# A change to a kernel

A Trainium2 kernel in raw Bass for eight cores. Each change is traced through the code before it is run; then its result is given, and at the end why.

## The inputs

From the reference program:

~~~python
kernel_name = 'mk_adaln_d1_jaxref_r8_c58ec4'
~~~

The reference program's inputs, by name, type and shape, before any split over the cores:

~~~text
L0_attn_x: float32 [8, 512, 128]
L0_attn_wq: float32 [1024, 128]
L0_attn_wk: float32 [1024, 128]
L0_attn_wv: float32 [1024, 128]
L0_attn_wo: float32 [128, 1024]
L0_ffn_g_shared: float32 [128]
L0_ffn_W1_s: float32 [2, 128, 512]
L0_ffn_b1_s: float32 [2, 512]
L0_ffn_W2_s: float32 [2, 512, 128]
L0_ffn_b2_s: float32 [2, 128]
L0_ffn_g_routed: float32 [128]
L0_ffn_W1_r: float32 [8, 128, 512]
L0_ffn_b1_r: float32 [8, 512]
L0_ffn_W2_r: float32 [8, 512, 128]
L0_ffn_b2_r: float32 [8, 128]
L0_ffn_centroids: float32 [128, 8]
L0_c: float32 [8, 128]
L0_wmod: float32 [128, 768]
~~~

## The kernel

This version passes the check below. Parts that the changes do not touch are left out, as marked.

~~~python
from contextlib import ExitStack
import concourse.bass as bass
from concourse import mybir
F32 = mybir.dt.float32
F32R = mybir.dt.float32r
ACT = mybir.ActivationFunctionType
ALU = mybir.AluOpType
AX = mybir.AxisListType
CORES = 8
P = 128
SEQ, C = 512, 128
CHUNKS, DH = 16, 64
PAIRS = CHUNKS // 2
GT = SEQ // CHUNKS
NPOS = GT * CHUNKS
GROUPS = SEQ // GT
QUADS, GQ = SEQ // P, P // GT
IT = NPOS // P
KQ = GQ * IT
TILES = QUADS * KQ
E_S, E_R, HID = 2, 8, 512
E = E_S + E_R
HT = HID // P
TOPK = 2
EPS_LN = 1e-5
EPS_RMS = float(2.0 ** -23)
EULER = 2.718281828459045
RING_S, RING_T, RING_P = 3, 2, 6
RING_H, RING_G, RING_Y, RING_W = 2, 4, 5, 2
EARLY = 7
T_LAG = 5
QK_AT, V_AT, Y_AT = (0, 3, 8, 11), (6, 14), (13, 15, 15, 15)
QK_OUT, QK_LO, V_OUT = 0, 1, 0
PV_AT = (13, 13, 13, 13, 17, 17, 17, 17)
O_AT = 18
TAIL, LAST_TAIL = 32, 77
LAST_PV, LAST_O, LAST_Y = (70, 73), 73, 75
LAST = 97
HALF_SEQ = SEQ // 2
E_HALVED = 6
HALF_TWO = (0, HALF_SEQ)
UNITS = ([(e, h, t, HALF_SEQ) for t in HALF_TWO for e in range(E_HALVED) for h in range(HT)]
         + [(e, h, 0, SEQ) for e in range(E_HALVED, E - 1) for h in range(HT)]
         + [(E - 1, h, t, HALF_SEQ) for t in HALF_TWO for h in range(HT)])
NU, NA = len(UNITS), E_HALVED * HT
MOD_AT, MOD_STEP, WARM, KEEP_WARM = 3, 2, 8, 5
SPLIT_PLAN = ((9, 33), (34, 38), (39, 43), (44, 45), (46, 48), (49, 51), (52, 53), (54, 56), (68, 73), (82, 83), (84, 88))
SPLIT_SLOTS = [k for first, last in SPLIT_PLAN for k in range(first, last)]
COPY_BEHIND = (1, 2, 5)
FIRST_V_AT = (1, 2)
A_AT = (66, 67, 69, 70, 70, 74, 74, 77, 78, 78, 78, 79, 79, 80, 81, 81, 82, 82, 82, 82, 85, 85, 87, 89, 90, 90, 91, 91, 94, 94,
        94, 95, 96)
ROUTE_STEP = 13
W2_LAG, END = 4, 9
GATES_AT = 31
SUMS = 1 + E_R
SUM_AT = (34, 48, 51, 52, 53, 56, 63, 65, 69, 74)
BACK_AT = 70
def end_of(n):
    e = min(n + 1, E - 1)
    return max(u for u in range(NU) if UNITS[u][0] == e and (n != SUMS - 1 or UNITS[u][2] == 0))
def sum_of(e):
    return max(0, e - E_S + 1)
def chain(eng, sem):
    seen = [0]
    def link(ins):
        seen[0] += 1
        ins.then_inc(sem, 1)
        eng.wait_ge(sem, seen[0])
    return link
def program(nc, dram):
    with ExitStack() as ctx:
        sem = lambda name: ctx.enter_context(nc.semaphore(name))
        sb = lambda name, shape, dt=F32: ctx.enter_context(nc.sbuf_tensor("t_" + name, shape, dt))
        psum = lambda name: ctx.enter_context(nc.psum_tensor(name, [P, 512], F32))
        ident, lower = sb("ident", [P, P]), sb("lower", [P, E_R, E_R])
        x, hT, hTq = sb("x", [P, QUADS, C]), sb("hT", [P, QUADS, P]), sb("hTq", [P, QUADS, P])
        mod = sb("mod", [P, 4, C])
        modT = sb("modT", [P, 3])
        unH, unL = sb("unH", [P, SEQ], F32R), sb("unL", [P, SEQ], F32R)
        wq, wk, wv, wo = (sb(name, [P, CHUNKS * DH]) for name in ("wq", "wk", "wv", "wo"))
        raw = sb("raw", [P, RING_W, 2, HID])
        b1, b2T, cent, g2 = sb("b1", [P, E * HT]), sb("b2T", [P, E]), sb("cent", [P, E_R]), sb("g2", [P, 2])
        b2s = sb("b2s", [P, 1])
        centH, centL = sb("centH", [P, E_R], F32R), sb("centL", [P, E_R], F32R)
        w_early = {name: sb("e" + name, [P, EARLY, HID], F32R) for name in ("w1H", "w1L", "w2H", "w2L")}
        cT, ec, sc = sb("cT", [P, 1]), sb("ec", [P, 1]), sb("sc", [P, 1])
        wmod = raw[:].rearrange("p r k n -> p (r k n)")[:, 0:6 * C]
        stats, mv, rstd = sb("stats", [P, 6]), sb("mv", [P, QUADS, 2]), sb("rstd", [P, QUADS])
        sign, signT = sb("sign", [P, 2, C]), sb("signT", [P, 1])
        Q, KH, KL = (sb(name, [P, 2, GQ, NPOS], F32R) for name in ("Q", "KH", "KL"))
        V = sb("V", [P, 2, GQ, IT, DH])
        prob = sb("prob", [P, RING_P, NPOS])
        PT = sb("PT", [P, GQ, IT, NPOS])
        O = sb("O", [P, PAIRS, P])
        nmax, den, rden = (sb(name, [P, RING_P]) for name in ("nmax", "den", "rden"))
        xq, uq, unq, gu = (sb(name, [P, C]) for name in ("xq", "uq", "unq", "gu"))
        sq, scB = unq, gu
        mv2, rstd2, ms, rr, inv = sb("mv2", [P, 2]), sb("rstd2", [P, 1]), sb("ms", [P, 1]), sb("rr", [P, 1]), sb("inv", [P, 1])
        euler, minus_half = sb("euler", [P, E_R]), sb("minus_half", [P, 1])
        neg_logit, score = sb("neg_logit", [P, QUADS, E_R]), sb("score", [P, QUADS, E_R])
        total, rank, gate = sb("total", [P, 1]), sb("rank", [P, E_R]), sb("gate", [P, QUADS, E_R])
        higher, same = sb("higher", [P, E_R, E_R]), sb("same", [P, E_R, E_R])
        gT = sb("gT", [P, SEQ])
        gates = nc.dram_tensor("gates", (E_R, SEQ), F32, kind="Internal").ap()
        GH, GL = KH[:, 1], KL[:, 1]
        acc = PT[:, 3, 3, :]
        def part(n):
            return PT[:, n // IT, n % IT, :]
        w_late = (Q[:, 0], KH[:, 0], KL[:, 0])
        W_PARTS = ("w1H", "w1L", "w2H", "w2L")
        def weights(name, e):
            return w_early[name][:, e, :] if e < EARLY else w_late[e - EARLY][:, W_PARTS.index(name), :]
        bank_s = [psum("bank_s%d" % i) for i in range(RING_S)]
        bank_t = [psum("bank_t%d" % i) for i in range(RING_T)]
        bank_o, bank_qkv, bank_yu = psum("bank_o"), psum("bank_qkv"), psum("bank_yu")
        VW = IT * DH
        ps_y, ps_u = bank_yu[:, 0:C], bank_yu[:, C:2 * C]
        first_k, first_q = (bank_s[0], bank_s[1], bank_s[2], bank_qkv), (bank_yu, bank_o)
        first_v = (bank_t[1][:, 0:VW], bank_t[1][:, VW:2 * VW], bank_o[:, 0:VW], bank_o[:, VW:2 * VW])
        ps_mod, ps_modT, ps_z = bank_yu, bank_t[1][:, 0:2], bank_t[0]
        bank_h, bank_y = (bank_s[0], bank_s[1]), (bank_t[0], bank_t[1], bank_o, bank_s[2], bank_qkv)
        bank_x, bank_back = bank_yu, (bank_yu, bank_t[0])
        c_loaded, small_loaded = sem("c_loaded"), sem("small_loaded")
        wmod_loaded = [sem("wmod_loaded%d" % i) for i in range(2)]
        x_loaded = [sem("x_loaded%d" % q) for q in range(QUADS)]
        wk_loaded = [sem("wk_loaded%d" % i) for i in range(2)]
        wq_loaded, hq_ready, wv_loaded, wo_loaded = sem("wq_loaded"), sem("hq_ready"), sem("wv_loaded"), sem("wo_loaded")
        expert_loaded = [sem("expert_loaded%d" % i) for i in range(RING_W)]
        const_ready, exp_c, silu_ready, modT_done, modT_ready, mod_done, mod_out, wo_ready = map(sem, (
            "const_ready", "exp_c", "silu_ready", "modT_done", "modT_ready", "mod_done", "mod_out", "wo_ready"))
        mv_ready, rstd_ready, z_ready, zT_done, h_ready = map(sem, (
            "mv_ready", "rstd_ready", "z_ready", "zT_done", "h_ready"))
        first_k_done, qk_done, part_hi, part_lo, k_copied, v_done, v_ready = map(sem, (
            "first_k_done", "qk_done", "part_hi", "part_lo", "k_copied", "v_done", "v_ready"))
        s_done, max_done, exp_done, rden_done, p_scaled, t_done, t_out, pv_done, o_dve, o_act, y_done = map(sem, (
            "s_done", "max_done", "exp_done", "rden_done", "p_scaled", "t_done", "t_out", "pv_done", "o_dve", "o_act",
            "y_done"))
        x_new, mv2_ready, rstd2_ready, u_ready, ms_ready, rr_ready, un_ready, x_out = map(sem, (
            "x_new", "mv2_ready", "rstd2_ready", "u_ready", "ms_ready", "rr_ready", "un_ready", "x_out"))
        unT_done, un_hi, un_lo, logit_done, logit_out, score_exp, cent_ready = map(sem, (
            "unT_done", "un_hi", "un_lo", "logit_done", "logit_out", "score_exp", "cent_ready"))
        w_split, h_done, g_ready, g_hi, g_lo, w2_done, y_gated, acc_done = map(sem, (
            "w_split", "h_done", "g_ready", "g_hi", "g_lo", "w2_done", "y_gated", "acc_done"))
        gate_ready, gT_done, gT_out, gate_out, back_done, res_ready, stored = map(sem, (
            "gate_ready", "gT_done", "gT_out", "gate_out", "back_done", "res_ready", "stored"))
        gates_stored, gate_loaded = sem("gates_stored"), [sem("gate_loaded%d" % i) for i in range(2)]
        dve_chain, pool_chain = sem("dve_chain"), sem("pool_chain")
        HALF = (slice(0, DH), slice(DH, P))
        def wait(eng, s, count):
            if count > 0:
                eng.wait_ge(s, count)
        def by_group(rows, bank):
            return bank[rows, :].rearrange("p (c g t) -> p c g t", c=4, g=GQ)
        def into_groups(buf, rows, par, half, odd):
            v = buf[rows, par, :, :].rearrange("p g (c o t) -> p o c g t", o=2, t=GT)
            return v[:, odd, 4 * half:4 * half + 4]
        def o_half(m, p, odd):
            slot = (2 * p + m) % GQ
            return (O[HALF[odd], :, slot * GT:(slot + 1) * GT],
                    bank_o[HALF[m], :].rearrange("p (c o t) -> p o c t", o=2, t=GT)[:, odd])
        def qk_bank(quad, f):
            return first_q[f - 2] if quad == 0 else bank_qkv
        def v_bank(quad, slot):
            return first_v[slot] if quad == 0 else bank_qkv[:, slot % 2 * VW:(slot % 2 + 1) * VW]
        def tail_quad(k, offset):
            if k == LAST_TAIL + offset:
                return QUADS - 1
            q, r = divmod(k - TAIL - offset, KQ)
            return q if r == 0 and 0 <= q < QUADS - 1 else None
        def out_pair(k):
            if k == LAST_O:
                return GROUPS // 2 - 1
            p, r = divmod(k - O_AT, 8)
            return p if r == 0 and 0 <= p < GROUPS // 2 - 1 else None
        def units_at(k):
            return [u for u, at in enumerate(A_AT) if at == k]
        def y_bank(s, t0):
            return bank_y[(s + (s == SUMS - 1 and t0 > 0)) % RING_Y]
        def g_buffer(u):
            return prob[:, (TILES + u % RING_G) % RING_P, 0:UNITS[u][3]]
        LATE_UNITS = range(len(A_AT), NU + END)
        def pe_qk(pe, quad, f):
            w, half = (wk, wq)[f // 2], f % 2
            if quad == 0:
                pe.wait_ge(wq_loaded, 16)
            else:
                if quad > 1 or f > 1:
                    pe.wait_ge(v_ready, GQ * quad + f - f % 2)
                if f % 2:
                    pe.wait_ge(part_lo, 2 * (4 * quad + f))
            pe.wait_ge(*((h_ready, quad + 1) if f < 2 else (hq_ready, quad + 1)))
            for c in range(4):
                pair = 4 * half + c
                mm = pe.matmul(qk_bank(quad, f)[:, c * P:(c + 1) * P], w[:, pair * P:(pair + 1) * P], (hT, hTq)[f // 2][:, quad, :],
                               start=True, stop=True)
            mm.then_inc(qk_done, 1)
        def pe_first_k(pe, n):
            half, odd = divmod(n, 2)
            if odd == 0:
                pe.wait_ge(wk_loaded[half], 16)
            pe.wait_ge(h_ready, 1)
            for c in range(4):
                chunk = 2 * (4 * half + c) + odd
                for m in range(2):
                    mm = pe.matmul(first_k[n][HALF[m], c * P:(c + 1) * P], wk[:, chunk * DH:(chunk + 1) * DH],
                                   hT[:, 0, :], start=True, stop=True, tile_position=(0, m * DH))
            mm.then_inc(first_k_done, 1)
        def pe_v(pe, quad, slot):
            if quad == 0 and slot == 0:
                pe.wait_ge(wv_loaded, 16)
            if quad == 0 and slot == 2:
                pe.wait_ge(part_lo, 8)
            if quad and slot % 2 == 0:
                pe.wait_ge(part_lo, 2 * (4 * quad + slot) + 4)
            rows = wv[:].rearrange("p (a c d) -> p c a d", c=4, d=DH)
            for c in range(4):
                mm = pe.matmul(v_bank(quad, slot)[c * GT:(c + 1) * GT, :], hT[:, quad, slot * GT:(slot + 1) * GT],
                               rows[:, c], start=True, stop=True, tile_position=(0, c * GT))
            mm.then_inc(v_done, 1)
        def pe_score(pe, k):
            if k < TILES:
# ... lines 223 to 232 left out
                for part in (KH, KL):
                    mm = pe.matmul(bank_s[k % RING_S][:], Q[:, par, slot, i * P:(i + 1) * P], part[:, par, slot, :],
                                   start=(part is KH), stop=(part is KL))
                mm.then_inc(s_done, 1)
        def pe_turn(pe, k):
            kt = k - T_LAG
            if 0 <= kt < TILES:
                if kt == 0:
                    pe.wait_ge(h_ready, QUADS)
                if kt == 1:
                    pe.wait_ge(v_ready, 2)
                pe.wait_ge(p_scaled, kt + 1)
                wait(pe, t_out, kt - RING_T + 1)
                for a in range(IT):
                    mm = pe.transpose(bank_t[kt % RING_T][:, a * P:(a + 1) * P],
                                      prob[:, kt % RING_P, a * P:(a + 1) * P], ident[:])
                mm.then_inc(t_done, 1)
        def pe_values(pe, k):
            quad, kq = divmod(k, KQ)
            if quad + 1 < QUADS and kq in V_AT:
                for slot in range(2):
                    pe_v(pe, quad + 1, 2 * V_AT.index(kq) + slot)
        def pe_products(pe, k):
            for j, at in enumerate(PV_AT):
                p, r = divmod(k - at, 8)
                if r == 0 and 0 <= p < GROUPS // 2 - 1:
                    pe_pv(pe, p, j)
                if k == LAST_PV[j // IT]:
                    pe_pv(pe, GROUPS // 2 - 1, j)
        def pe_project(pe, k):
            quad, kq = divmod(k, KQ)
            if quad + 1 < QUADS and kq in QK_AT:
                pe_qk(pe, quad + 1, QK_AT.index(kq))
        def pe_out(pe, k):
            quad, kq = k // KQ - 1, k % KQ
            last = k == LAST_Y
            if last:
                quad = QUADS - 1
            elif not (kq in Y_AT and 0 <= quad < QUADS - 1):
                return
            if last or kq == Y_AT[0]:
# ... lines 274 to 277 left out
            for c in range(PAIRS):
                if last or kq == Y_AT[c // 2]:
                    mm = pe.matmul(ps_y, O[:, c, :], wo[:, c * C:(c + 1) * C], start=(c == 0), stop=(c == PAIRS - 1),
                                   skip_group_check=True)
            if last or kq == Y_AT[-1]:
                mm.then_inc(y_done, 1)
        def pe_tail(pe, k):
            quad = tail_quad(k, 6)
            if quad is not None:
                pe.wait_ge(un_ready, quad + 1)
                wait(pe, logit_out, quad)
                pe.transpose(ps_u, unq[:], ident[:]).then_inc(unT_done, 1)
            quad = tail_quad(k, 9)
            if quad is not None:
# ... lines 292 to 295 left out
                for n, (un, ce) in enumerate(((unH, centH), (unL, centH), (unH, centL))):
                    mm = pe.matmul(ps_u[:, 0:E_R], un[:, cols], ce[:], start=(n == 0), stop=(n == 2),
                                   skip_group_check=True)
                mm.then_inc(logit_done, 1)
        def pe_slot(pe, k):
            pe_score(pe, k)
            pe_values(pe, k)
            pe_turn(pe, k)
            pe_products(pe, k)
            pe_tail(pe, k)
            pe_project(pe, k)
            pe_out(pe, k)
            for u in units_at(k):
                pe_unit(pe, u)
        def pe_pv(pe, p, j):
# ... lines 311 to 318 left out
            for m in range(2):
                g = 2 * p + m
                mm = pe.matmul(bank_o[HALF[m], cols], V[:, (g // GQ) % 2, g % GQ, a, :], PT[:, g % GQ, a, cols],
                               start=(a == 0), stop=(a == IT - 1), tile_position=(0, m * DH), skip_group_check=True)
            if j == 7:
                mm.then_inc(pv_done, 1)
        def pe_unit(pe, u):
            if u < NU:
# ... lines 327 to 332 left out
                if u == NA:
                    pe.wait_ge(un_lo, QUADS)
                wait(pe, g_ready, u - RING_H + 1)
                for n_pass, (w, un) in enumerate((("w1H", unH), ("w1H", unL), ("w1L", unH))):
                    mm = pe.matmul(bank_h[u % RING_H][:, 0:n], weights(w, e)[:, h * P:(h + 1) * P], un[:, t0:t0 + n],
                                   start=(n_pass == 0), stop=(n_pass == 2))
                mm.then_inc(h_done, 1)
                if u == GATES_AT:
                    pe.wait_ge(gate_ready, QUADS)
                    for q in range(QUADS):
                        mm = pe.transpose(bank_x[0:E_R, q * P:(q + 1) * P], gate[:, q, :], ident[:])
                    mm.then_inc(gT_done, 1)
            v = u - W2_LAG
            if 0 <= v < NU:
# ... lines 347 to 362 left out
                for n_pass, (w, g) in enumerate((("w2H", GH), ("w2H", GL), ("w2L", GH))):
                    mm = pe.matmul(y_bank(s, t0)[:, t0:t0 + n], weights(w, e)[:, h * P:(h + 1) * P],
                                   g[:, v % RING_G, 0:n], start=bool(first and n_pass == 0),
                                   stop=bool(closes and n_pass == 2), skip_group_check=True)
                mm.then_inc(w2_done, 1)
        def back_at(q):
            return bank_back[q // 2][:, q % 2 * P:(q % 2 + 1) * P]
        def pe_back(pe, half):
            if half == 0:
                pe.wait_ge(gT_out, 1)
                pe.wait_ge(acc_done, E_R - 2)
                pe.wait_ge(y_gated, SUMS - 1)
            for n, rows in enumerate((acc, part(SUMS - 2), part(SUMS - 1))):
                if n == 2:
                    pe.wait_ge(y_gated, SUMS + half)
                for q in range(2 * half, 2 * half + 2):
                    mm = pe.matmul(back_at(q), rows[:, q * P:(q + 1) * P], ident[:], start=(n == 0 and q % 2 == 0),
                                   stop=(n == 2), is_transpose=True, skip_group_check=True)
            mm.then_inc(back_done, 1)
        def act_qk(act, quad, f):
            for odd in range(2):
                act.wait_ge(qk_done, 4 * quad + f - 1)
                act.activation(into_groups((KH, Q)[f // 2], HALF[0], quad % 2, f % 2, odd),
                               by_group(HALF[odd], qk_bank(quad, f)), ACT.Copy).then_inc(part_hi, 1)
        def act_score(act, k):
            if k < TILES:
                act.wait_ge(max_done, k + 1)
                wait(act, t_done, k - RING_P + 1)
                r = k % RING_P
                act.activation(prob[:, r, :], bank_s[k % RING_S][:], ACT.Exp, bias=nmax[:, r:r + 1],
                               accum_out=den[:, r:r + 1]).then_inc(exp_done, 1)
        def act_project(act, k):
            quad, kq = divmod(k - QK_OUT, KQ)
            if 0 <= quad and quad + 1 < QUADS and kq in QK_AT:
                act_qk(act, quad + 1, QK_AT.index(kq))
        def act_turn(act, k):
            kt = k - T_LAG
            if 0 <= kt < TILES:
                g, i = divmod(kt, IT)
                act.wait_ge(t_done, kt + 1)
                if i == 0:
                    wait(act, pv_done, g // 2 - 1)
                act.activation(PT[:, g % GQ, :, i * P:(i + 1) * P],
                               bank_t[kt % RING_T][:].rearrange("p (a q) -> p a q", a=IT), ACT.Copy).then_inc(t_out, 1)
        def act_out(act, k):
            p = out_pair(k)
            if p is not None:
                act.wait_ge(pv_done, p + 1)
                wait(act, y_done, p // 2)
                for odd in range(2):
                    o, sums = o_half(1, p, odd)
                    act.activation(o, sums, ACT.Copy).then_inc(o_act, 1)
        def act_first_k(act, n):
            act.wait_ge(first_k_done, n + 1)
            act.activation(into_groups(KH, slice(0, P), 0, *divmod(n, 2)), by_group(slice(0, P), first_k[n]), ACT.Copy
                           ).then_inc(part_hi, 1)
        def act_slot(act, k):
            act_out(act, k)
            act_turn(act, k)
            act_project(act, k)
            act_score(act, k)
            quad = tail_quad(k, 3)
            if quad is not None:
                act.wait_ge(u_ready, quad + 1)
                act.activation(sq[:], uq[:], ACT.Square, accum_out=ms[:]).then_inc(ms_ready, 1)
            quad = tail_quad(k, 7)
            if quad is not None:
                act.wait_ge(unT_done, quad + 1)
                act.activation(unH[:, quad * P:(quad + 1) * P], ps_u, ACT.Copy).then_inc(un_hi, 1)
            if k == TILES + 1:
                act.preload_act_table_set("gelu_and_others")
            for u in units_at(k):
                act_unit(act, u)
# ... lines 436 to 456 left out
        def dve_qk(dve, quad, f, odd):
            dve.wait_ge(part_hi, 2 * (4 * quad + f) + odd + 1)
            hi, lo = ((KH, KL), (Q, Q))[f // 2]
            dve.tensor_tensor(into_groups(lo, HALF[f // 2], quad % 2, f % 2, odd), by_group(HALF[odd], qk_bank(quad, f)),
                              into_groups(hi, HALF[0], quad % 2, f % 2, odd), ALU.subtract).then_inc(part_lo, 1)
        def dve_first_k(dve, n):
            dve.wait_ge(part_hi, n + 1)
            dve.tensor_tensor(into_groups(KL, slice(0, P), 0, *divmod(n, 2)), by_group(slice(0, P), first_k[n]),
                              into_groups(KH, slice(0, P), 0, *divmod(n, 2)), ALU.subtract).then_inc(part_lo, 1)
        def dve_v(dve, quad, slot):
            dve.wait_ge(v_done, GQ * quad + slot - slot % 2 + 2)
            wait(dve, pv_done, 2 * (quad - 2) + slot // 2 + 1)
            dve.tensor_copy(V[:, quad % 2, slot, :, :], v_bank(quad, slot).rearrange("p (a d) -> p a d", d=DH)
                            ).then_inc(v_ready, 1)
        def dve_slot(dve, link, k):
            p = out_pair(k)
            if p is not None:
                dve.wait_ge(pv_done, p + 1)
                wait(dve, y_done, p // 2)
                for odd in range(2):
                    o, sums = o_half(0, p, odd)
                    dve.tensor_copy(o, sums).then_inc(o_dve, 1)
            if k < TILES:
                r = k % RING_P
                dve.wait_ge(s_done, k + 1)
                dve.tensor_reduce(nmax[:, r:r + 1], bank_s[k % RING_S][:], AX.X, ALU.max, negate=True
                                  ).then_inc(max_done, 1)
            quad, kq = divmod(k - QK_LO, KQ)
            if 0 <= quad and quad + 1 < QUADS and kq in QK_AT:
                for odd in range(2):
                    dve_qk(dve, quad + 1, QK_AT.index(kq), odd)
            quad, kq = divmod(k - V_OUT, KQ)
            if 0 <= quad and quad + 1 < QUADS and kq in V_AT:
                for slot in range(2):
                    dve_v(dve, quad + 1, 2 * V_AT.index(kq) + slot)
            if 1 <= k <= TILES:
                r = (k - 1) % RING_P
                dve.wait_ge(exp_done, k)
                dve.reciprocal(rden[:, r:r + 1], den[:, r:r + 1]).then_inc(rden_done, 1)
            dve_tail(dve, link, k)
            for u in units_at(k):
                dve_unit(dve, u)
# ... lines 499 to 560 left out
                dve.wait_ge(score_exp, quad + 1)
                link(dve.tensor_scalar(mine, mine, 1.0, None, ALU.add))
                link(dve.reciprocal(mine, mine))
            if step == 1:
                dve.tensor_reduce(total[:], mine, AX.X, ALU.add)
                dve.tensor_tensor(higher[:], other, this, ALU.is_gt)
                link(dve.tensor_tensor(same[:], other, this, ALU.is_equal))
                link(dve.tensor_tensor(same[:], same[:], lower[:], ALU.mult))
            if step == 2:
                link(dve.tensor_tensor(higher[:], higher[:], same[:], ALU.add))
                dve.reciprocal(total[:], total[:])
                link(dve.tensor_reduce(rank[:], higher[:], AX.X, ALU.add))
            if step == 3:
                link(dve.scalar_tensor_tensor(out=rank[:], in0=rank[:], scalar=TOPK - 0.5, in1=mine, op0=ALU.is_lt,
                                              op1=ALU.mult))
                dve.tensor_scalar(gate[:, quad, :], rank[:], total[:], None, ALU.mult).then_inc(gate_ready, 1)
        def dve_unit(dve, u):
            v = u - 1
            if 0 <= v < NU:
                n = UNITS[v][3]
                dve.wait_ge(g_hi, v + 1)
                dve.tensor_tensor(GL[:, v % RING_G, 0:n], g_buffer(v), GH[:, v % RING_G, 0:n], ALU.subtract
                                  ).then_inc(g_lo, 1)
            if u in SUM_AT:
                n = SUM_AT.index(u)
                s, cols = min(n, SUMS - 1), slice(0, SEQ)
                if n >= SUMS - 1:
                    cols = slice((n - SUMS + 1) * HALF_SEQ, (n - SUMS + 2) * HALF_SEQ)
                dve.wait_ge(w2_done, end_of(n) + 1)
                out, y = part(s)[:, cols], y_bank(s, cols.start)[:, cols]
                if s == 0:
                    ins = dve.tensor_scalar(out, y, b2s[:], modT[:, 2:3], ALU.add, ALU.mult)
                else:
                    dve.wait_ge(gate_out, s)
                    ins = dve.scalar_tensor_tensor(out=out, in0=y, scalar=b2T[:, E_S + s - 1:E_S + s], in1=out,
                                                   op0=ALU.add, op1=ALU.mult)
                ins.then_inc(y_gated, 1)
        def dve_back(dve, half):
            quads = slice(2 * half, 2 * half + 2)
            dve.wait_ge(back_done, half + 1)
            dve.tensor_tensor(x[:, quads, :], bank_back[half][:, 0:HALF_SEQ].rearrange("p (q c) -> p q c", c=C),
                              x[:, quads, :], ALU.add).then_inc(res_ready, 1)
        def split_step(pool, i):
            e, step = divmod(i, 5)
            w1, w2 = raw[:, e % RING_W, 0, :], raw[:, e % RING_W, 1, :]
            if e == EARLY and step == 0:
                pool.wait_ge(s_done, (QUADS - 1) * KQ)
            if step == 0:
                pool.wait_ge(expert_loaded[e % RING_W], 32 * (e // RING_W + 1))
                k = 0 if e < E_S else 1
                split_link(pool.tensor_scalar(w1, w1, g2[:, k:k + 1], 1.0, ALU.mult, ALU.mult))
            if step == 1:
                split_link(pool.tensor_scalar(weights("w1H", e), w1, 1.0, 0.0, ALU.mult, ALU.add))
            if step == 2:
                pool.tensor_tensor(weights("w1L", e), w1, weights("w1H", e), ALU.subtract).then_inc(w_split, 1)
            if step == 3:
                split_link(pool.tensor_scalar(weights("w2H", e), w2, 1.0, 0.0, ALU.mult, ALU.add))
            if step == 4:
                pool.tensor_tensor(weights("w2L", e), w2, weights("w2H", e), ALU.subtract).then_inc(w_split, 1)
        pool_links = []
        def split_link(ins):
            pool_links[0](ins)
        def pool_slot(pool, k):
            kt = k - 1
            if 0 <= kt < TILES:
                r = kt % RING_P
                pool.wait_ge(rden_done, kt + 1)
                pool.tensor_scalar(prob[:, r, :], prob[:, r, :], rden[:, r:r + 1], 1.0, ALU.mult, ALU.mult
                                   ).then_inc(p_scaled, 1)
            quad = tail_quad(k, 1)
            if quad is not None:
                pool.wait_ge(mv2_ready, quad + 1)
                pool_links[0](pool.tensor_scalar(rstd2[:], mv2[:, 1:2], EPS_LN, 1.0, ALU.add, ALU.mult))
                pool.tensor_tensor(rstd2[:], rstd2[:], minus_half[:], ALU.pow).then_inc(rstd2_ready, 1)
            quad = tail_quad(k, 4)
            if quad is not None:
                pool.wait_ge(ms_ready, quad + 1)
                pool_links[0](pool.tensor_scalar(rr[:], ms[:], C * EPS_RMS, 1.0, ALU.add, ALU.mult))
                pool.tensor_tensor(rr[:], rr[:], minus_half[:], ALU.pow).then_inc(rr_ready, 1)
                pool_links[0](pool.tensor_tensor(gu[:], uq[:], mod[:, 3, :], ALU.mult))
                pool.tensor_tensor(x[:, quad, :], xq[:], gu[:], ALU.add).then_inc(x_out, 1)
            quad = tail_quad(k, 11)
            if quad is not None:
                pool.wait_ge(logit_out, quad + 1)
                pool.tensor_tensor(score[:, quad, :], euler[:], neg_logit[:, quad, :], ALU.pow).then_inc(score_exp, 1)
            if k in SPLIT_SLOTS:
                split_step(pool, SPLIT_SLOTS.index(k))
        def load_expert(eng, e):
            w1, w2, i = ("w1s", "w2s", e) if e < E_S else ("w1r", "w2r", e - E_S)
            done = expert_loaded[e % RING_W]
            eng.dma_start(raw[:, e % RING_W, 0, :], dram[w1][i]).then_inc(done, 16)
            eng.dma_start(raw[:, e % RING_W, 1, :].rearrange("p (h c) -> p h c", h=HT),
                          dram[w2][i].rearrange("(h p) c -> p h c", p=P)).then_inc(done, 16)
        def copy_keys(sp, quad):
            for half in range(2):
                for buf, ready in ((KH, part_hi), (KL, part_lo)):
                    sp.wait_ge(ready, 2 * (4 * quad + half) + 2)
                    cols = slice(8 * half * GT, 8 * (half + 1) * GT)
                    sp.dma_start(buf[HALF[1], quad % 2, :, cols].bitcast(F32),
                                 buf[HALF[0], quad % 2, :, cols].bitcast(F32)).then_inc(k_copied, 16)
        block = ctx.enter_context(nc.Block())
        @block.sync
        def _(sp):
            xr = dram["x"].rearrange("(q p) c -> p q c", p=P)
            sp.dma_start(x[:, 0, :], xr[:, 0, :]).then_inc(x_loaded[0], 16)
            sp.dma_start(wmod[:, 0:2 * C], dram["wmod"][:, 0:2 * C]).then_inc(wmod_loaded[0], 16)
            for i in range(2):
                cols = slice(i * 4 * P, (i + 1) * 4 * P)
                sp.dma_start(wk[:, cols], dram["wkT"][:, cols]).then_inc(wk_loaded[i], 16)
            sp.dma_start(wq[:], dram["wqT"]).then_inc(wq_loaded, 16)
            sp.dma_start(wv[:], dram["wvT"]).then_inc(wv_loaded, 16)
            sp.dma_start(wmod[:, 2 * C:], dram["wmod"][:, 2 * C:]).then_inc(wmod_loaded[1], 16)
            for name, t in (("cent", cent), ("g2", g2), ("b1", b1), ("b2T", b2T)):
                sp.dma_start(t[:], dram[name]).then_inc(small_loaded, 16)
            sp.dma_start(wo[:], dram["woT"]).then_inc(wo_loaded, 16)
            sp.wait_ge(mod_done, 2)
            for e in range(E):
                if e >= RING_W:
                    sp.wait_ge(w_split, 2 * (e - RING_W + 1))
                load_expert(sp, e)
                if e in COPY_BEHIND:
                    copy_keys(sp, COPY_BEHIND.index(e) + 1)
            sp.wait_ge(gT_out, 1)
            sp.dma_start(gates, gT[0:E_R, :]).then_inc(gates_stored, 16)
            sp.wait_ge(gates_stored, 16)
            for s in range(1, SUMS):
                sp.dma_start(part(s), gates[s - 1, :].partition_broadcast(P)).then_inc(gate_loaded[(s - 1) // 4], 16)
            out = dram["out"].rearrange("(q p) c -> p q c", p=P)
            for i in range(2):
                half = slice(i * QUADS // 2, (i + 1) * QUADS // 2)
                sp.wait_ge(res_ready, i + 1)
                sp.dma_start(out[:, half, :], x[:, half, :]).then_inc(stored, 16)
            sp.wait_ge(stored, 32)
        @block.tensor
        def _(pe):
            pe.wait_ge(const_ready, 1)
            for i in range(WARM):
                pe.matmul(bank_s[0][:, 0:P], ident[:], ident[:], start=True, stop=True)
            pe.wait_ge(silu_ready, 1)
            pe.wait_ge(wmod_loaded[0], 16)
            for k in range(2):
                mm = pe.matmul(ps_modT[:, k:k + 1], wmod[:, k * C:(k + 1) * C], sc[:], start=True, stop=True)
            mm.then_inc(modT_done, 1)
            pe.wait_ge(z_ready, 1)
            pe.transpose(ps_z[:, 0:P], hT[:, 0, :], ident[:]).then_inc(zT_done, 1)
            for i in range(KEEP_WARM):
                pe.matmul(bank_s[0][:, 0:P], ident[:], ident[:], start=True, stop=True)
            for n in range(4):
                pe_first_k(pe, n)
            for f in range(2, 4):
                pe_qk(pe, 0, f)
            pe.wait_ge(z_ready, QUADS)
            for q in range(1, QUADS):
                mm = pe.transpose(ps_z[:, q * P:(q + 1) * P], hT[:, q, :], ident[:])
            mm.then_inc(zT_done, 1)
            for k in range(LAST):
                pe_slot(pe, k)
                if k in FIRST_V_AT:
                    for slot in range(2):
                        pe_v(pe, 0, 2 * FIRST_V_AT.index(k) + slot)
                if k == MOD_AT:
                    pe.wait_ge(wmod_loaded[1], 16)
                    pe.wait_ge(silu_ready, 2)
                    pe.matmul(ps_mod[:], scB[:], wmod[:, 2 * C:6 * C], start=True, stop=True).then_inc(mod_done, 1)
                if k == MOD_AT + MOD_STEP:
                    pe.wait_ge(mod_out, 1)
                    pe.matmul(ps_mod[:, 0:1], wmod[:, 5 * C:6 * C], sc[:], start=True, stop=True).then_inc(mod_done, 1)
            for u in LATE_UNITS:
                if u == BACK_AT:
                    pe_back(pe, 0)
                pe_unit(pe, u)
            pe_back(pe, 1)
        @block.scalar
        def _(act):
            act.preload_act_table_set("exp_and_others")
            act.dma_start(cT[:], dram["cT"]).then_inc(c_loaded, 16)
            xr = dram["x"].rearrange("(q p) c -> p q c", p=P)
            for q in range(1, QUADS):
                act.dma_start(x[:, q, :], xr[:, q, :]).then_inc(x_loaded[q], 16)
            act.wait_ge(c_loaded, 16)
            act.activation(ec[:], cT[:], ACT.Exp, scale=-1.0).then_inc(exp_c, 1)
            act.wait_ge(modT_ready, 1)
            for q in range(QUADS):
                act.wait_ge(zT_done, min(q, 1) + 1)
                act.activation(hT[:, q, :], ps_z[:, q * P:(q + 1) * P], ACT.Identity, scale=modT[:, 1:2],
                               bias=modT[:, 0:1]).then_inc(h_ready, 1)
                if q == 0:
                    for n in range(4):
                        act_first_k(act, n)
                    for f in range(2, 4):
                        act_qk(act, 0, f)
            for k in range(LAST):
                act_slot(act, k)
                if k == MOD_AT:
                    act.wait_ge(mod_done, 1)
                    act.activation(mod[:].rearrange("p k c -> p (k c)"), ps_mod[:], ACT.Copy).then_inc(mod_out, 1)
                if k == MOD_AT + MOD_STEP:
                    act.wait_ge(mod_done, 2)
                    act.activation(modT[:, 2:3], ps_mod[:, 0:1], ACT.Copy).then_inc(mod_out, 1)
            for u in LATE_UNITS:
                act_unit(act, u)
        @block.vector
        def _(dve):
            link = chain(dve, dve_chain)
            def statistics(q):
                dve.wait_ge(x_loaded[q], 16)
                wait(dve, mv_ready, q)
                link(dve.bn_stats(stats[:], x[:, q, :]))
                dve.bn_aggr(mv[:, q, :], stats[:]).then_inc(mv_ready, 1)
            def normalized(q):
                dve.wait_ge(mv_ready, q + 1)
                dve.wait_ge(rstd_ready, q + 1)
                dve.tensor_scalar(hT[:, q, :], x[:, q, :], mv[:, q, 0:1], rstd[:, q:q + 1], ALU.subtract, ALU.mult
                                  ).then_inc(z_ready, 1)
            statistics(0)
            dve.wait_ge(exp_c, 1)
            link(dve.tensor_scalar(ec[:], ec[:], 1.0, None, ALU.add))
            link(dve.reciprocal(ec[:], ec[:]))
            dve.tensor_tensor(sc[:], ec[:], cT[:], ALU.mult).then_inc(silu_ready, 1)
            normalized(0)
            dve.wait_ge(modT_done, 1)
            dve.tensor_copy(modT[:, 0:1], ps_modT[:, 0:1])
            dve.tensor_scalar(modT[:, 1:2], ps_modT[:, 1:2], 1.0, None, ALU.add).then_inc(modT_ready, 1)
            statistics(1)
            dve.wait_ge(silu_ready, 1)
            dve.tensor_copy(scB[:], sc[:].to_broadcast([P, P])).then_inc(silu_ready, 1)
            statistics(2)
            dve_first_k(dve, 0)
            dve_first_k(dve, 1)
            statistics(3)
            dve_first_k(dve, 2)
            dve_first_k(dve, 3)
            for q in range(1, QUADS):
                normalized(q)
            for f in range(2, 4):
                for odd in range(2):
                    dve_qk(dve, 0, f, odd)
            for k in range(LAST):
                dve_slot(dve, link, k)
                if k in FIRST_V_AT:
                    for slot in range(2):
                        dve_v(dve, 0, 2 * FIRST_V_AT.index(k) + slot)
                if 0 <= k - MOD_AT - MOD_STEP - 1 < 8:
                    dve_mod(dve, link, k - MOD_AT - MOD_STEP - 1)
                if k == MOD_AT + 12:
                    dve.wait_ge(small_loaded, 64)
                    link(dve.tensor_copy(centH[:], cent[:]))
                    dve.tensor_tensor(centL[:], cent[:], centH[:], ALU.subtract).then_inc(cent_ready, 1)
                    dve.tensor_tensor(b2s[:], b2T[:, 0:1], b2T[:, 1:2], ALU.add)
            for u in LATE_UNITS:
                if u == BACK_AT:
                    dve_back(dve, 0)
                dve_unit(dve, u)
            dve_back(dve, 1)
        @block.gpsimd
        def _(pool):
            link = chain(pool, pool_chain)
            pool_links.append(link)
            link(pool.memset(ident[:], 0.0))
            pool.affine_select(out=ident[:], in_=ident[:], compare_op=ALU.not_equal, fill=1.0, base=0,
                               pattern=[[-1, P]], channel_multiplier=1).then_inc(const_ready, 1)
            link(pool.memset(minus_half[:], -0.5))
            def scaled(q):
                pool.wait_ge(h_ready, q + 1)
                pool.tensor_scalar(hTq[:, q, :], hT[:, q, :], float(DH) ** -0.5, 1.0, ALU.mult, ALU.mult
                                   ).then_inc(hq_ready, 1)
            for q in range(QUADS):
                if q == 1:
                    scaled(0)
                pool.wait_ge(mv_ready, q + 1)
                link(pool.tensor_scalar(rstd[:, q:q + 1], mv[:, q, 1:2], EPS_LN, 1.0, ALU.add, ALU.mult))
                pool.tensor_tensor(rstd[:, q:q + 1], rstd[:, q:q + 1], minus_half[:], ALU.pow).then_inc(rstd_ready, 1)
            for q in range(1, QUADS):
                scaled(q)
            link(pool.memset(lower[:], 1.0))
            pool.affine_select(out=lower[:], in_=lower[:], compare_op=ALU.is_gt, fill=0.0, base=0,
                               pattern=[[1, E_R], [-1, E_R]], channel_multiplier=0)
            pool.memset(euler[:], EULER)
            for k in range(LAST):
                pool_slot(pool, k)
            for s in range(1, SUMS):
                if s % 4 == 1:
                    pool.wait_ge(gate_loaded[s // 4], 64)
                pool.tensor_scalar(part(s), part(s), modT[:, 2:3], 1.0, ALU.mult, ALU.mult).then_inc(gate_out, 1)
            for s in range(1, SUMS - 2):
                pool.wait_ge(y_gated, s + 1)
                wait(pool, acc_done, s - 1)
                pool.tensor_tensor(acc, part(0) if s == 1 else acc, part(s), ALU.add).then_inc(acc_done, 1)
def kernel(L0_attn_x, L0_attn_wq, L0_attn_wk, L0_attn_wv, L0_attn_wo, L0_ffn_g_shared, L0_ffn_W1_s, L0_ffn_b1_s,
           L0_ffn_W2_s, L0_ffn_b2_s, L0_ffn_g_routed, L0_ffn_W1_r, L0_ffn_b1_r, L0_ffn_W2_r, L0_ffn_b2_r,
           L0_ffn_centroids, L0_c, L0_wmod):
    import numpy as np
    import concourse.bacc as bacc
    from concourse.bass_utils import run_bass_kernel_spmd
    a = lambda v: np.asarray(v)
    shared = {
        "wqT": a(L0_attn_wq).T, "wkT": a(L0_attn_wk).T, "wvT": a(L0_attn_wv).T,
        "woT": a(L0_attn_wo).T.reshape(PAIRS, P, C).transpose(1, 0, 2).reshape(P, PAIRS * C),
        "wmod": a(L0_wmod),
        "g2": np.stack([a(L0_ffn_g_shared), a(L0_ffn_g_routed)], axis=1),
        "w1s": a(L0_ffn_W1_s), "w2s": a(L0_ffn_W2_s), "w1r": a(L0_ffn_W1_r), "w2r": a(L0_ffn_W2_r),
        "b1": np.concatenate([a(L0_ffn_b1_s), a(L0_ffn_b1_r)]).reshape(E * HT, P).T,
        "b2T": np.concatenate([a(L0_ffn_b2_s), a(L0_ffn_b2_r)]).T, "cent": a(L0_ffn_centroids),
    }
    shared = {k + "_dram": np.ascontiguousarray(v) for k, v in shared.items()}
    rows, cond = a(L0_attn_x), a(L0_c)
    maps = [dict(shared, x_dram=np.ascontiguousarray(rows[b]), cT_dram=np.ascontiguousarray(cond[b:b + 1].T))
            for b in range(CORES)]
    nc = bacc.Bacc("TRN2", target_bir_lowering=False, num_devices=1)
    dram = {k[:-5]: nc.dram_tensor(k, v.shape, F32, kind="ExternalInput").ap() for k, v in maps[0].items()}
    dram["out"] = nc.dram_tensor("out_dram", (SEQ, C), F32, kind="ExternalOutput").ap()
    program(nc, dram)
    r = run_bass_kernel_spmd(nc, maps, core_ids=list(range(CORES)))
    return np.stack([r.results[b]["out_dram"] for b in range(CORES)])
~~~

## The check

Each version is built for the chip and then run in the instruction-level simulator with its race detector on. The run must end, and the outputs must be finite and agree with the reference within bounds. A version can fail by a data race, a semaphore race, a deadlock, NaN or inf, wrong values, a read of memory that it has not written, or a refusal by the build. The simulator fills memory that was never written with NaN and refuses most reads of bytes that still belong to an earlier tile. The race detector takes semaphore waits and drains, with what follows from them, as order. Queue order serves between TensorE's matmuls and transposes, except in the row-tile case below; on another engine it does not order a compute instruction's write after an earlier compute instruction's read, whatever the distance. It also counts as data races, when nothing orders them, two engines on one PSUM bank and 32-partition quadrant, reads included; two matmuls from different row tiles of one tiling mode into one bank and quadrant; and two Pool instructions in which different Q7 cores both read or both write the same 16 partitions, the cores being counted from each operand's start partition. A wait on an engine's compute instruction covers its earlier compute instructions. Most reads of SBUF or PSUM bytes last written under another tensor's name are refused, padding included.

## Change 1, to the kernel above

~~~diff
--- before.py
+++ after.py
@@ -47,7 +47,7 @@
 SPLIT_PLAN = ((9, 33), (34, 38), (39, 43), (44, 45), (46, 48), (49, 51), (52, 53), (54, 56), (68, 73), (82, 83), (84, 88))
 SPLIT_SLOTS = [k for first, last in SPLIT_PLAN for k in range(first, last)]
 COPY_BEHIND = (1, 2, 5)
-FIRST_V_AT = (1, 2)
+FIRST_V_AT, X_AT, Z_AT = (1, 2), 1, 3
 A_AT = (66, 67, 69, 70, 70, 74, 74, 77, 78, 78, 78, 79, 79, 80, 81, 81, 82, 82, 82, 82, 85, 85, 87, 89, 90, 90, 91, 91, 94, 94,
         94, 95, 96)
 ROUTE_STEP = 13
@@ -668,6 +668,8 @@
                 cols = slice(i * 4 * P, (i + 1) * 4 * P)
                 sp.dma_start(wk[:, cols], dram["wkT"][:, cols]).then_inc(wk_loaded[i], 16)
             sp.dma_start(wq[:], dram["wqT"]).then_inc(wq_loaded, 16)
+            for q in range(1, QUADS):
+                sp.dma_start(x[:, q, :], xr[:, q, :]).then_inc(x_loaded[q], 16)
             sp.dma_start(wv[:], dram["wvT"]).then_inc(wv_loaded, 16)
             sp.dma_start(wmod[:, 2 * C:], dram["wmod"][:, 2 * C:]).then_inc(wmod_loaded[1], 16)
             for name, t in (("cent", cent), ("g2", g2), ("b1", b1), ("b2T", b2T)):
@@ -709,12 +711,15 @@
                 pe_first_k(pe, n)
             for f in range(2, 4):
                 pe_qk(pe, 0, f)
-            pe.wait_ge(z_ready, QUADS)
-            for q in range(1, QUADS):
-                mm = pe.transpose(ps_z[:, q * P:(q + 1) * P], hT[:, q, :], ident[:])
-            mm.then_inc(zT_done, 1)
+            pe.wait_ge(z_ready, 2)
+            pe.transpose(ps_z[:, P:2 * P], hT[:, 1, :], ident[:]).then_inc(zT_done, 1)
             for k in range(LAST):
                 pe_slot(pe, k)
+                if k == Z_AT:
+                    pe.wait_ge(z_ready, QUADS)
+                    for q in range(2, QUADS):
+                        mm = pe.transpose(ps_z[:, q * P:(q + 1) * P], hT[:, q, :], ident[:])
+                    mm.then_inc(zT_done, 1)
                 if k in FIRST_V_AT:
                     for slot in range(2):
                         pe_v(pe, 0, 2 * FIRST_V_AT.index(k) + slot)
@@ -734,23 +739,24 @@
         def _(act):
             act.preload_act_table_set("exp_and_others")
             act.dma_start(cT[:], dram["cT"]).then_inc(c_loaded, 16)
-            xr = dram["x"].rearrange("(q p) c -> p q c", p=P)
-            for q in range(1, QUADS):
-                act.dma_start(x[:, q, :], xr[:, q, :]).then_inc(x_loaded[q], 16)
             act.wait_ge(c_loaded, 16)
             act.activation(ec[:], cT[:], ACT.Exp, scale=-1.0).then_inc(exp_c, 1)
             act.wait_ge(modT_ready, 1)
-            for q in range(QUADS):
-                act.wait_ge(zT_done, min(q, 1) + 1)
+            def modulated(q):
+                act.wait_ge(zT_done, min(q, 2) + 1)
                 act.activation(hT[:, q, :], ps_z[:, q * P:(q + 1) * P], ACT.Identity, scale=modT[:, 1:2],
                                bias=modT[:, 0:1]).then_inc(h_ready, 1)
-                if q == 0:
-                    for n in range(4):
-                        act_first_k(act, n)
-                    for f in range(2, 4):
-                        act_qk(act, 0, f)
+            modulated(0)
+            for n in range(4):
+                act_first_k(act, n)
+            for f in range(2, 4):
+                act_qk(act, 0, f)
+            modulated(1)
             for k in range(LAST):
                 act_slot(act, k)
+                if k == Z_AT:
+                    for q in range(2, QUADS):
+                        modulated(q)
                 if k == MOD_AT:
                     act.wait_ge(mod_done, 1)
                     act.activation(mod[:].rearrange("p k c -> p (k c)"), ps_mod[:], ACT.Copy).then_inc(mod_out, 1)
@@ -781,22 +787,25 @@
             dve.wait_ge(modT_done, 1)
             dve.tensor_copy(modT[:, 0:1], ps_modT[:, 0:1])
             dve.tensor_scalar(modT[:, 1:2], ps_modT[:, 1:2], 1.0, None, ALU.add).then_inc(modT_ready, 1)
-            statistics(1)
             dve.wait_ge(silu_ready, 1)
             dve.tensor_copy(scB[:], sc[:].to_broadcast([P, P])).then_inc(silu_ready, 1)
-            statistics(2)
             dve_first_k(dve, 0)
             dve_first_k(dve, 1)
-            statistics(3)
+            statistics(1)
             dve_first_k(dve, 2)
             dve_first_k(dve, 3)
-            for q in range(1, QUADS):
-                normalized(q)
+            normalized(1)
             for f in range(2, 4):
                 for odd in range(2):
                     dve_qk(dve, 0, f, odd)
             for k in range(LAST):
                 dve_slot(dve, link, k)
+                if k == X_AT:
+                    for q in range(2, QUADS):
+                        statistics(q)
+                if k == X_AT + 1:
+                    for q in range(2, QUADS):
+                        normalized(q)
                 if k in FIRST_V_AT:
                     for slot in range(2):
                         dve_v(dve, 0, 2 * FIRST_V_AT.index(k) + slot)
@@ -824,20 +833,26 @@
                 pool.wait_ge(h_ready, q + 1)
                 pool.tensor_scalar(hTq[:, q, :], hT[:, q, :], float(DH) ** -0.5, 1.0, ALU.mult, ALU.mult
                                    ).then_inc(hq_ready, 1)
-            for q in range(QUADS):
-                if q == 1:
-                    scaled(0)
+            def deviation(q):
                 pool.wait_ge(mv_ready, q + 1)
                 link(pool.tensor_scalar(rstd[:, q:q + 1], mv[:, q, 1:2], EPS_LN, 1.0, ALU.add, ALU.mult))
                 pool.tensor_tensor(rstd[:, q:q + 1], rstd[:, q:q + 1], minus_half[:], ALU.pow).then_inc(rstd_ready, 1)
-            for q in range(1, QUADS):
-                scaled(q)
+            deviation(0)
+            scaled(0)
+            deviation(1)
+            scaled(1)
             link(pool.memset(lower[:], 1.0))
             pool.affine_select(out=lower[:], in_=lower[:], compare_op=ALU.is_gt, fill=0.0, base=0,
                                pattern=[[1, E_R], [-1, E_R]], channel_multiplier=0)
             pool.memset(euler[:], EULER)
             for k in range(LAST):
                 pool_slot(pool, k)
+                if k == X_AT:
+                    for q in range(2, QUADS):
+                        deviation(q)
+                if k == Z_AT + 1:
+                    for q in range(2, QUADS):
+                        scaled(q)
             for s in range(1, SUMS):
                 if s % 4 == 1:
                     pool.wait_ge(gate_loaded[s // 4], 64)
~~~

### Trace

**Step 1. Inventory, in diff order.**
- Constants: `X_AT` = 1 and `Z_AT` = 3 are new; `FIRST_V_AT` stays (1, 2).
- SP: the loads of `x[:, 1..3, :]` now issue after `wq`, on `x_loaded[1..3]`.
- PE: of quads 1 to 3, only quad 1 is transposed into `ps_z` (`bank_t[0]`, columns 128:256) before slot 0; quads 2 and 3 (columns 256:512) follow slot 3.
- ACT: its x loads go; `modulated(q)` writes `hT[:, q]`, with q = 0, 1 before the loop and q = 2, 3 after slot 3.
- DVE: statistics(1) sits between first_k(1) and first_k(2), normalized(1) follows first_k(3), statistics(2, 3) follow slot 1, normalized(2, 3) follow slot 2.
- Pool: deviation(0), scaled(0), deviation(1), scaled(1) first; deviation(2, 3) after slot 1; scaled(2, 3) after slot 4.

**Step 2. x loads.** `xr` is defined at the top of the SP block. The ACT block's `xr` goes together with its only use. Each `x_loaded[q]` receives exactly one DMA of 16, and `statistics` waits for 16 on it. `normalized(q)` reads `x` later on the same engine behind `mv_ready`. No SP wait stands ahead of these loads, so they cannot be blocked.

**Step 3. Counts of `zT_done`.** Increments: quad 0 → 1, quad 1 → 2, quads 2 and 3 together → 3. Waits `min(q, 2) + 1` give 1, 2, 3, 3. The increment to 3 is on the last transpose; the Trainium skill's TensorE page has matmuls complete in program order, so quad 2 is covered as well. All increments come from PE alone, so no other increment can satisfy these waits.

**Step 4. First transpose against ACT in `bank_t[0]`.** Could PE write columns 128:256 while `modulated(0)` reads columns 0:128? That would be a conflict on one bank and quadrant. `pe_first_k` runs earlier on PE with `pe.wait_ge(h_ready, 1)`, which is `modulated(0)`'s completion. Ordered.

**Step 5. Second transposes against `modulated(1)`.** The waits beside them are only `z_ready, QUADS`, and DVE's normalized(2, 3) do not obviously follow ACT's read of `ps_z`. Is the bank free? In slot 0, `pe_project` has quad = 0, kq = 0, which is in `QK_AT`, so it calls `pe_qk(pe, 1, 0)`. That executes `pe.wait_ge(h_ready, 2)`. The second increment is `modulated(1)`. PE has therefore seen that read finish long before slot 3's transposes.

**Step 6. `bank_t[0]` afterwards.** The first turn is kt = 0 at k = 5, under `pe.wait_ge(h_ready, QUADS)`, which is 4. The increments 3 and 4 come from `modulated(2)` and `modulated(3)`. V products at k = 1 and 2 use `bank_t[1]` and `bank_o`, not `bank_t[0]`. Closed by the h_ready wait.

**Step 7. Weaker `z_ready` wait.** Formerly PE waited for 4 before slot 0, which also showed that DVE had left the first K banks `bank_s[0..2]` and `bank_qkv`. Now it waits for 2. The second increment is `normalized(1)`, placed after `dve_first_k(dve, 3)`, so it covers all four DVE reads. DVE's `part_hi` waits through 4 cover ACT's four reads too. `pe_qk(1, 0)` into `bank_qkv` and slot 0 into `bank_s[0]` are thus after them. The DVE reads of `bank_yu` and `bank_o` come later, but `pe_v(0, 2)` at k = 2 waits `part_lo, 8` (4 first-K plus 4 Q parts), before `bank_o` is rewritten and before `ps_mod` at k = 3. `bank_t[1]` held `ps_modT`; its DVE reads precede `normalized(1)`.

**Step 8. Can the start-up stall?** Pool: deviation(0) needs `mv_ready` 1; scaled(0) needs `h_ready` 1, from normalized(0), the PE transpose and `modT_ready`. None of these needs deviation(1). PE's `pe_qk(0, 2)` gets `hq_ready` 1. DVE does statistics(1) after first_k(1), then normalized(1) on `rstd_ready` 2. PE gets `z_ready` 2, ACT gets `zT_done` 2 after its Q copies, and Pool's scaled(1) gets `h_ready` 2. It starts.

**Step 9. Loop order.**
- DVE slot 1 needs `s_done` 2, `exp_done` 1 and `part_hi` 9 and 10 for `dve_qk(1, 0)`. ACT slot 0 supplies the last two after `qk_done` 3. Its reciprocal raises `rden_done` to 1, which Pool slot 1 needs.
- Statistics(2, 3) then raise `mv_ready` to 3 and 4. Pool deviation(2, 3) follow slot 1 and raise `rstd_ready` to 4.
- DVE slot 2 needs `s_done` 3 and `exp_done` 2; then normalized(2, 3). Pool is ahead of its slot 2 at that point, so there is no cycle.
- PE slot 3, including its score and `part_lo` 10, comes before `z_ready` 4. ACT slot 3 needs `max_done` 4, whose reduce in DVE slot 3 waits only for that score. Then `zT_done` 3, then `h_ready` 4.
- Pool slot 4 needs `rden_done` 4, from DVE slot 4; scaled(2, 3) need `h_ready` 4. ACT slot 4 and PE slot 4 do not wait for them in the printed lines.

The waits in `pe_score` are partly left out and are not guessed at.

**Step 10. DVE first V copies.** `dve_v` at k = 1 now runs behind statistics(3), and at k = 2 behind normalized(3). PE needs `v_ready` 2 at k = 6 for kt = 1. PE's products of k = 1, 2 need none of these copies, so `v_done` 2 and 4 arrive. The `v_ready` order is unchanged.

**Step 11. Later readers.** `pe_qk(2, 0)` is at k = 16 with `h_ready` 3; `pe_qk(2, 2)` is at k = 24 with `hq_ready` 3, given after Pool slot 4. `pe_qk(1, 2)` at k = 8 needs `hq_ready` 2, given before the loop. `pe_v(1, ·)` at k = 6 reads `hT[:, 1]`, behind `h_ready` 2.

**Step 12. Same-engine hazards.** DVE: could `bn_stats` for q = 2 overwrite `stats` while q = 1's `bn_aggr` reads it? `wait(dve, mv_ready, q)` waits for 2, the completion of that aggregate; q = 3 waits for 3. `link` is the closure also passed to `dve_slot`, so its count stays consecutive. Pool: `rstd` is rewritten in place behind `link`, with the same closure in `pool_links`. ACT overwrites `hT[:, q]` after `zT_done`, hence after PE's read. `modT[:, 0:2]` is ready by `modT_ready`, and column 2 is first written at k = 5. The new order of `scB` keeps its `silu_ready` wait of 1 and increment to 2.

**Step 13. Weighing.** No fault remains on the printed lines. The riskiest new access is PE's write of quads 2 and 3 into `bank_t[0]` against ACT's read of quad 1; `h_ready, 2` in slot 0's `pe_qk` closes it. The operands and shapes match the earlier instructions, so the values should not change. The forecast is a pass, with slight doubt from the omitted waits.

Verdict before the run: it passes the check (chance of passing: 93 in 100).

### Result

The version passed the check.

## Why change 1 passed

A near version failed with a data race:

~~~text
PsumBankConflict: PSUM bank conflict (core 0): Activation READ(bank_t0) and the earlier PE WRITE(bank_t0) both use PSUM bank 3, partitions 0-31, and nothing orders them: the earlier instruction is PE instruction #91 and engine Activation is only synchronized with PE instructions through #90.
Prior Instruction I-252 :  PE Matmult out=[dt.float32@bank_t0_set+384:[[512, 128], [1, 128]]] in=[dt.float32@t_ident_set:[[128, 128], [1, 128]], dt.float32@t_hT_set+384:[[512, 128], [1, 128]]] start_tensor_calc=True stop_tensor_calc=True is_transpose=True tile_size=(128, 128) tile_position=(0, 0)  update:S[zT_done]++1
[cut]
~~~

From that version to this one:

~~~diff
--- before.py
+++ after.py
@@ -719,5 +719,6 @@
                     pe.wait_ge(z_ready, QUADS)
                     for q in range(2, QUADS):
-                        pe.transpose(ps_z[:, q * P:(q + 1) * P], hT[:, q, :], ident[:]).then_inc(zT_done, 1)
+                        mm = pe.transpose(ps_z[:, q * P:(q + 1) * P], hT[:, q, :], ident[:])
+                    mm.then_inc(zT_done, 1)
                 if k in FIRST_V_AT:
                     for slot in range(2):
@@ -743,5 +744,5 @@
             act.wait_ge(modT_ready, 1)
             def modulated(q):
-                act.wait_ge(zT_done, q + 1)
+                act.wait_ge(zT_done, min(q, 2) + 1)
                 act.activation(hT[:, q, :], ps_z[:, q * P:(q + 1) * P], ACT.Identity, scale=modT[:, 1:2],
                                bias=modT[:, 0:1]).then_inc(h_ready, 1)
~~~

The place most easily broken is `ps_z`, which is `bank_t[0]`: ACT reads quad 2 there right after PE has transposed quads 2 and 3 into the same bank, on all 128 partitions. The columns are disjoint, but the PSUM page of the Trainium skill sets the rule by bank and quadrant, so ACT must not read quad 2 while quad 3 is being written.

Two lines keep this right. `mm.then_inc(zT_done, 1)` stands once after the loop, on the last transpose. `act.wait_ge(zT_done, min(q, 2) + 1)` makes quads 2 and 3 both wait for 3. So ACT starts only after both writes.

The near version incremented after each transpose (3, then 4) and waited for `q + 1`, so quad 2 started at 3. Its message names the PE write at `bank_t0_set+384`, the quad 3 columns, as PE instruction #91, with ACT synchronized only through #90. The read is likely that of `modulated(2)`; the printed part does not give its columns.

The kernel before the change had the same guard: one increment for quads 1 to 3, and `min(q, 1) + 1`. The opposite risk, PE writing while ACT still reads quad 1, is closed by `pe.wait_ge` on `h_ready` 2 in slot 0's `pe_qk`.

The trace in hindsight. The forecast was right. Step 3 decided it: one increment to 3 on the last transpose, and waits of 1, 2, 3, 3. It argued from completion counts that quad 2's data is covered, and did not say that quad 3's write shares the bank with quad 2's read, which is what the near version failed on. Step 13 named the quad 1 read as the riskiest access, and step 5 closes that one by `h_ready` 2. Step 9 left the waits in `pe_score` open because they are left out, and step 13 kept a slight doubt for omitted waits. The pass settles both for the simulator; a chip was not run.

To carry over. When several PE writes to one PSUM bank and quadrant are moved or split and another engine reads them piece by piece, check that the first read waits for the last write of the batch, or that PE waits for that read before its next write there, even where the columns are disjoint.
